# A change to a kernel

A Trainium2 kernel in raw Bass. Each change is traced through the code before it is run; then its result is given, and at the end why.

## The inputs

The reference program's inputs, by name, type and shape:

~~~text
x: float32 [6250, 128]
src: int32 [200000]
dst: int32 [200000]
edge_attr_32: float32 [200000, 32]
L0_gnn_W1: float32 [128, 128]
L0_gnn_b1: float32 [128]
L0_gnn_W2: float32 [128, 128]
L0_gnn_b2: float32 [128]
L1_gnn_W1: float32 [160, 128]
L1_gnn_b1: float32 [128]
L1_gnn_W2: float32 [256, 128]
L1_gnn_b2: float32 [128]
~~~

## The kernel

This version passes the check below. Parts that the changes do not touch are left out, as marked.

~~~python
import itertools
from contextlib import ExitStack
import concourse.bass as bass
from concourse import mybir
F32 = mybir.dt.float32
F32R = mybir.dt.float32r
BF16 = mybir.dt.bfloat16
F16 = mybir.dt.float16
I32 = mybir.dt.int32
ALU = mybir.AluOpType
ACT = mybir.ActivationFunctionType
AX = mybir.AxisListType
P = 128
N = 6250
E = 200000
D = 128
DE = 32
GB = 4
NG = 13
NB = GB * NG
NP = NB * P
GN = GB * P
TC = 4
CE = TC * P
SLOTS = 8
HALF = SLOTS // 2
NCH = 392
NT = NCH * TC
EP = NT * P
# ... lines 30 to 36 left out
STRIP = 256
# ... lines 38 to 40 left out
STRIPS = -(-NW // SW)
LAST_WIDTH = TARGETS - (STRIPS - 1) * STRIP
STORED = STRIPS - 2
# ... lines 44 to 55 left out
SB = (N + P - 1) // P
RANGES = 24
RT = 32
DT = RANGES * RT
ROW_WORDS = DE + 2
RANGE_ROWS = P * SB
PERM_ROWS = RANGES * RANGE_ROWS + DT * P
TILE_GROUPS = [(0, 8), (8, 16), (16, 24), (24, RT)]
RANK_BATCH = 4
RANKS_BEFORE_STARTS = 14
OWN_EDGE = 8192.0
UNIT_TILES = [4, 3] * 7
DU = len(UNIT_TILES)
LO_UNITS = 4
LO_PARTS = -(-DU // LO_UNITS)
LO_BLOCKS = sum(UNIT_TILES[:LO_UNITS])
LO_TURNED_AT = (7, DU + 10)
LO_LOADED_AT = ({DU - 4: (0, 1), DU - 2: (2,), DU: (3,)}, {2 * DU - 1: (0, 1), 2 * DU: (2,), 2 * DU + 1: (3,)})
FIRST_TURN = DT // (SLOTS * TC)
PAIRS = RANGES // 2
# ... lines 76 to 78 left out
LAST_CHUNKS = (TURNS - FIRST_TURN) * SLOTS - (PAIRS - 1) * PAIR_CHUNKS
MESSAGE_CHUNKS = (PAIRS - 1) * PAIR_CHUNKS + LAST_CHUNKS
PAIR_STEPS = PAIR_UNITS + 2
# ... lines 82 to 87 stand in the diff
SPLITS += (NW - len(SPLITS)) * [(1, 1)]
VISITS = [sum(k) for k in SPLITS]
# ... lines 90 to 97 left out
WIDE_BLOCKS = 2
WIDE_SLOTS = 4
APPLIED = [(STRIPS - 1, STRIPS - 2)] + [(k, k + 1) for k in range(0, STORED - 1, 2)] + [(STORED - 1,)]
PIECES = [(a, min(a + WIDE_BLOCKS, SB)) for a in range(0, SB, WIDE_BLOCKS)]
LAST_PIECES = [(a, min(a + 2 * WIDE_BLOCKS, SB)) for a in range(0, SB, 2 * WIDE_BLOCKS)]
HALF_BLOCKS = 24
WIDENED_BY = ["dve" if p % 2 == 0 else "act" for p in range(len(PIECES))]
# ... lines 105 to 107 left out
assert NP >= SB * P - 1 + P and TARGETS < SB * P and EP >= E and NCH % SLOTS == 0 and NT % (2 * HT) == 0
assert STRIPS % 2 == 1 and LAST_WIDTH % W == 0 and len(VISITS) == NW and KEYS <= 512 and SB == 12 * SEGS + 1 and STRIP % P == 0
# ... lines 110 to 115 stand in the diff
    with ExitStack() as ctx:
        def sb(name, shape, dt=F32):
# ... lines 118 to 120 left out
        def sem(name):
            return ctx.enter_context(nc.semaphore(name))
        tables = [nc.dram_tensor(f"table{k}", (NP, D), F32, kind="Internal").ap() for k in range(3)]
        tiles_dram = nc.dram_tensor("tiles", (2, NT), I32, kind="Internal").ap()
        starts_dram = nc.dram_tensor("starts_of_nodes", (NP, 1), I32, kind="Internal").ap()
        own_dram = nc.dram_tensor("own", (P, NP), F32, kind="Internal").ap()
        permuted = nc.dram_tensor("permuted", (PERM_ROWS, ROW_WORDS), I32, kind="Internal").ap()
        lo_dram = nc.dram_tensor("block_lows", (2, SB * P), BF16, kind="Internal").ap()
# ... lines 129 to 139 left out
        ident_bf = sb("ident_bf", [P, P], BF16)
# ... lines 141 to 150 left out
        agg = sb("agg", [P, NP])
# ... lines 152 to 155 left out
        region_a = sb("region_a", [P, SB * STRIP])
# ... lines 157 to 163 left out
        used = [0]
        def carve(columns, dt=F32):
            a = used[0]
            used[0] += columns
            assert used[0] <= SB * STRIP
            return region_a[:, a:a + columns].bitcast(dt)
# ... lines 170 to 174 left out
        hot_hi = carve(HT * NB, BF16).rearrange("p (s t n) -> p s t n", s=2, t=HT)
        tile_min = carve(NT, I32)
        tile_max = carve(NT, I32)
        rows_i = carve(CQ * CE, I32)
        assert VB * 4 * P <= SB * STRIP
        split_edges = region_a[:, 0:VB * 2 * P].rearrange("p (v k e) -> p v k e", v=VB, k=2)
        used[0] = 0
# ... lines 182 to 188 stand in the diff
        block_dst = [carve(SB) for _ in range(2)]
# ... lines 190 to 195 stand in the diff
        x1 = region_b[:, 0:NB * D].rearrange("p (b d) -> p b d", d=D)
        a = SB * P
        blank = region_b[:, a:a + SB * ROW_WORDS].bitcast(I32)
        a += SB * ROW_WORDS
# ... lines 200 to 256 left out
        lo_turned = per_node[:, 0:P // 2].bitcast(BF16)
# ... lines 258 to 267 left out
        zero_bf = sb("zero_bf", [P, P], BF16)
# ... lines 269 to 282 left out
        normed, tab, own = by_node(pair(0)), by_node(pair(2)), by_node(pair(4))
# ... lines 284 to 286 left out
        ps_sum = [ps("ps_sum0", [P, 512]), ps("ps_sum1", [P, 512])]
        ps_extra = ps("ps_extra", [P, 512])
        pre_banks = ps("pre_banks", [P, 1024])
        ps_pre = [pre_banks[:, k * 512:(k + 1) * 512] for k in range(2)]
        pre_halves = pre_banks[:].rearrange("p (k h c) -> p k h c", k=2, h=2)
        ps_turn = ps("ps_turn", [P, 512])
# ... lines 293 to 300 left out
        x_loaded = sem("x_loaded")
# ... lines 302 to 327 left out
        rows_staged = [sem("rows_staged_0"), sem("rows_staged_1")]
        scattered = [sem(f"scattered_{j}") for j in range(2)]
# ... lines 330 to 334 left out
        G = {k: sem(f"node_{k}") for k in (
            "stats", "moments", "std", "normed", "turned", "sums", "back", "x1",
            "feat", "products", "tab", "biased", "own_turned", "own", "part", "rest", "h2")}
# ... lines 338 to 340 left out
        own_stored = sem("own_stored")
        own_restored = sem("own_restored")
        C = {k: sem(f"count_{k}") for k in ("hot", "built", "evacuated", "stored_a", "stored_b", "loaded_a", "loaded_b")}
        applied = [sem("applied_0"), sem("applied_1")]
        widened = {k: sem(f"widened_{k}") for k in ("dve", "act")}
        consumed = sem("consumed")
        strip_added = [sem("strip_added_0"), sem("strip_added_1")]
        flag_ready = sem("flag_ready")
# ... lines 349 to 354 stand in the diff
                "idx_a", "idx_b", "onehot", "summed", "added") + every * ("x_onehot", "x_summed", "x_added")}
        full_passes = [gather_sems(f"full_{n}") for n in range(2)]
        msg_pass = gather_sems("msg", True, 1)
        attr_loaded = [sem("attr_loaded_a"), sem("attr_loaded_b")]
# ... lines 359 to 361 left out
        B = {k: sem(f"block_{k}") for k in ("landed_0", "landed_1", "staged", "prepared", "turned", "lo_turned", "lo_evicted", "lo_stored", "lo_loaded_0",
# ... lines 363 to 369 left out
        def widened_upto(k, p, engine):
            return k * WIDENED_BY.count(engine) + WIDENED_BY[:p].count(engine)
        def blocks_of(g):
            return slice(g * GB, min((g + 1) * GB, SB))
        def group(n, g):
            return g + n * NG
        def tables_stored(engine, n):
            for q in range(2):
                engine.wait_ge(tab_stored[q], 16 * ((NG + 1 - q) // 2) * (n + 1))
# ... lines 379 to 383 left out
        def unit_tiles(u):
            first = sum(UNIT_TILES[:u])
# ... lines 386 to 425 left out
        def _(sp):
# ... lines 427 to 443 left out
            sp.dma_start(tile_min, tiles_dram[0:1, :].to_broadcast([P, NT])).then_inc(tiles_moved, 16)
            sp.dma_start(tile_max, tiles_dram[1:2, :].to_broadcast([P, NT])).then_inc(tiles_moved, 16)
            sp.dma_start(agg[:], t["x_nodes"].rearrange("p b d -> p (b d)")).then_inc(x_loaded, 16)
# ... lines 447 to 451 left out
            for j in range(TC):
                sp.dma_start(edge_w[DE * j:DE * (j + 1), j, :], t["L1_gnn_W1"][D:D + DE, :]).then_inc(message_inputs_loaded, 16)
# ... lines 454 to 459 left out
            def store_table(n):
                table = tables[n].rearrange("(g b p) d -> g p b d", b=GB, p=P)
                for g in range(NG):
                    sp.wait_ge(G["tab"], group(n, g) + 1)
                    sp.dma_start(table[g], messages_of[:, g * GB:(g + 1) * GB] if n == 2 else tab[g % 2]
                                 ).then_inc(tab_stored[g % 2], 16)
# ... lines 466 to 475 stand in the diff
                            sp.wait_ge(rows_added, k * PAIR_CHUNKS + (i * SLOTS + HALF * h + HALF + 2))
                            load_attributes(k * PAIR_TURNS + (i + 1), h)
                            if (i, h) == (1, 0) and not last:
                                sp.wait_ge(B["prepared"], k * 2 + 1)
                                sp.sem_inc(held["sp"], 1)
                                sp.wait_ge(B["staged"], k * PAIR_UNITS + DU)
                                load_blocks(k + 1, 0)
                    if not last:
                        sp.wait_ge(B["prepared"], k * 2 + 2)
                        sp.sem_inc(held["sp"], 1)
                        sp.wait_ge(B["staged"], k * PAIR_UNITS + PAIR_UNITS)
# ... lines 487 to 496 stand in the diff
            def load_edges(e, messages=False):
                def load_indices(at, h):
                    sp.dma_start(idx[:, h], t["src_t"][:, bass.ds(at * (SLOTS * TC) + h * HALF * TC, HALF * TC)]
# ... lines 500 to 502 left out
                with sp.Fori(0, TURNS) as i:
                    for h in range(2):
                        if messages:
                            sp.wait_ge(e["added"], i * SLOTS + HALF * (h + 1))
                            sp.dma_start(attr[:, h * HALF:(h + 1) * HALF],
                                         t["attr_t"][:, bass.ds(i * SLOTS + h * HALF, HALF)]
                                         ).then_inc(attr_loaded[h], 16)
                    for h in range(2):
                        for s in range(h * HALF, (h + 1) * HALF, e["apart"]):
# ... lines 512 to 514 left out
                    sp.wait_ge(e["idx_" + "ab"[h]], TURNS * 16 + 16)
                    sp.sem_inc(held["sp"], 1)
            def full(n):
# ... lines 518 to 539 stand in the diff
                load_mixed()
            with sp.If(flagged > 0):
                load_edges(msg_pass, True)
            rows_out = out.rearrange("(g b p) d -> g p b d", b=GB, p=P)
# ... lines 544 to 549 left out
        def _(pool):
# ... lines 551 to 584 left out
            def stage(r):
                pool.dma_start(edge_rows_of[:, r % 2], t["edge_cols"][:, r * RT:(r + 1) * RT].rearrange("p t c -> p (t c)")
                               ).then_inc(rows_staged[r % 2], 16)
            def scatter(r, pace=lambda k: None):
                pool.wait_ge(ranked, r + 1)
                pool.wait_ge(rows_staged[r % 2], 16 * (r // 2 + 1))
                for k in range(RT):
                    if k == RT // 2 and 1 <= r < RANGES - 1:
                        pool.wait_ge(scattered[(r - 1) % 2], ((r - 1) // 2 + 1) * RT * 16)
                        stage(r + 1)
                    pace(k)
                    nc.gpsimd.indirect_dma_start(
                        permuted, bass.IndirectOffsetOnAxis(ap=slot_of_edge[:, r * RT + k:r * RT + k + 1], axis=0),
                        edge_rows_of[:, r % 2, k * ROW_WORDS:(k + 1) * ROW_WORDS], None,
                    ).then_inc(scattered[r % 2], 16)
            def beside_windows(i):
                pool.wait_ge(C["evacuated"], BANKS + window_at(i, PACED[0] * RT))
            def beside_pieces(i):
                pieces = ((len(APPLIED) - 1) * len(PIECES) + len(LAST_PIECES)) * i // (PACED[1] * RT)
# ... lines 604 to 610 stand in the diff
            mixed = mixed_of(pool)
            with pool.If(mixed < 1):
                tiles = t["dst_rows"].rearrange("r q (t e) -> (r q t) e", e=P)
                for q, blocks in enumerate(SEARCHES):
                    pool.wait_ge(tiles_found, q + 1)
                    for b in blocks:
                        nc.gpsimd.indirect_dma_start(
                            node_tiles[:, b].bitcast(I32), None, tiles,
                            bass.IndirectOffsetOnAxis(ap=tile_of_i[:, b:b + 1], axis=0)).then_inc(node_tiles_gathered[q // 3], 16)
            pool.wait_ge(starts_moved, 16)
            for b in range(VB):
                nc.gpsimd.indirect_dma_start(
                    visit_start[:, b:b + 1], None, starts_dram,
                    bass.IndirectOffsetOnAxis(ap=visit_plan[:, 0, b:b + 1], axis=0)).then_inc(starts_gathered, 16)
            pool.wait_ge(visit_rows_ready, 1)
            for b in range(VB):
                nc.gpsimd.indirect_dma_start(
                    visit_edges[:, b].rearrange("p k e -> p (k e)"), None, t["edge_rows"],
                    bass.IndirectOffsetOnAxis(ap=visit_row[:, b:b + 1], axis=0)).then_inc(visits_gathered, 16)
            pool.wait_ge(blanked, 16 * (RANGES + 1))
            def full(n):
                tables_stored(pool, n)
                pool.wait_ge(G["own"], NG * (n + 1))
# ... lines 634 to 638 left out
            for n in range(3):
                for r in range(PHASED[n]):
                    scatter(next(ranges), lambda k: beside_phase(n, r * RT + k))
                if n == 0:
# ... lines 643 to 645 left out
                    flagged = pool.value_load(flag[0:1, 0:1], min_val=0, max_val=1)
# ... lines 647 to 663 left out
        def _(pe):
            mm = nc.tensor.matmul
# ... lines 666 to 703 left out
            def turn(to, of):
# ... lines 705 to 707 left out
            def node_phase(n):
                def turned(g):
# ... lines 710 to 714 left out
                    turn(turn_bank[g % 2], lambda b: normed[g % 2][:, b]).then_inc(G["turned"], 1)
                def products(g):
                    k = group(n, g)
                    pe.wait_ge(G["feat"], k + 1)
                    if g >= 2:
                        pe.wait_ge(G["tab"], k - 1)
# ... lines 721 to 724 left out
                def own_turned(g):
                    k = group(n, g)
                    pe.wait_ge(G["biased"], k + 1)
                    if g >= 2:
                        pe.wait_ge(G["own"], k - 1)
                    turn(own_bank[g % 2], lambda b: own[g % 2][:, b]).then_inc(G["own_turned"], 1)
                def back(g):
                    if g >= 2:
                        pe.wait_ge(G["x1"], g - 1)
                    turn(own_bank[g % 2], lambda b: agg[:, g * GN + b * P:g * GN + (b + 1) * P]).then_inc(G["back"], 1)
                if n == 2:
                    pe.wait_ge(G["sums"], 2)
                    back(0)
                    back(1)
                if n != 1:
                    turned(0)
                for g in range(NG):
# ... lines 742 to 747 stand in the diff
                        turned(g + 1)
                if n < 2:
                    own_turned(NG - 1)
            def sum_chunk(e, i, s, lhs):
                c = i * SLOTS + s
                if e["every"]:
                    more = pe.value_load(chunk_window[0:1, 1, bass.ds(c, 1)], min_val=0, max_val=NP // CW)
# ... lines 755 to 807 left out
            def apply_wide(k, p):
                a, b = pieces_of(k)[p]
                slot = (k * len(PIECES) + p) % WIDE_SLOTS
                engine = WIDENED_BY[p]
# ... lines 812 to 866 left out
            flagged = pe.value_load(flag[0:1, 0:1], min_val=0, max_val=1)
# ... lines 868 to 874 left out
            def messages_mixed():
# ... lines 876 to 898 left out
                def turn_lows(k, r):
                    pe.wait_ge(B["prepared"], k * 2 + r + 1)
                    pe.wait_ge(B["lo_evicted"], k * 2 + r + 1)
                    mm(ps_turn[0:SB, 0:P], block_lo[r][:, 0:SB], ident_bf[:], start=True, stop=True).then_inc(B["lo_turned"], 1)
# ... lines 903 to 927 left out
                def pair_of(k, chunks, last):
                    for u in range(PAIR_STEPS):
# ... lines 930 to 939 left out
                            block_sums(k, u - 2)
                        if u == LO_TURNED_AT[0]:
# ... lines 942 to 954 stand in the diff
            with pe.If(flagged > 0):
                pe.sem_inc(msg_pass["summed"], 2)
                with pe.Fori(0, TURNS) as i:
                    edge_turn(msg_pass, i, True)
            for g in range(NG):
                pe.wait_ge(fin["free"], max(g, 1))
                for b in range(GB):
# ... lines 962 to 968 left out
        def _(act):
# ... lines 970 to 973 left out
            with act.If(mixed < 1):
# ... lines 975 to 979 left out
                for q, blocks in enumerate(SEARCHES):
                    act.wait_ge(node_tiles_gathered[q // 3], 16 * (len(blocks) if q == 3 else SEARCHES[2][-1] + 1))
                    for b in blocks:
                        nc.scalar.activation(node_tiles[:, b], node_tiles[:, b].bitcast(I32), ACT.Sign, bias=node_half[:, b:b + 1], scale=-1.0,
# ... lines 984 to 989 stand in the diff
                    act.wait_ge(G["moments"], m + 1)
                    nc.scalar.activation(std[:, g % 2], moments[:, g % 2, :, 1], ACT.Sqrt, bias=eps[:]).then_inc(G["std"], 1)
                def features(g):
# ... lines 993 to 997 left out
                    if g >= 2:
                        act.wait_ge(G["products"], group(n, g) - 1)
                    nc.scalar.activation(feat[g % 2], agg[:, g * GN:(g + 1) * GN] if n == 1 else turn_bank[g % 2][:], ACT.Relu
                                         ).then_inc(G["feat"], 1)
                    if n == 2:
                        nc.scalar.activation(h2[:, g * GN:(g + 1) * GN], turn_bank[g % 2][:], ACT.Relu).then_inc(G["h2"], 1)
                def part(g, j):
                    k = group(n, g)
                    if n:
                        hold(G["tab"], k + 1)
                        blocks = blocks_of(g)
                        nc.scalar.activation(halves[:, blocks, 0], tab[g % 2][:, 0:blocks.stop - blocks.start], ACT.Copy).then_inc(G["part"], 1)
# ... lines 1010 to 1012 left out
                    else:
                        hold(G["tab"], k + 1)
                    of = (upper(tab[g % 2]), upper(rest[0]), rest[1])[j]
                    nc.scalar.activation(parts[:, g * GB:(g + 1) * GB, j], of, ACT.Copy).then_inc(G["part"], 1)
# ... lines 1017 to 1022 stand in the diff
                if n == 1:
                    features(1)
                for g in range(NG):
                    if n != 1 and g + 1 < NG:
                        std_of(g + 1)
# ... lines 1028 to 1033 stand in the diff
                        part(done, 0)
                        own_columns(done)
                        if n == 0:
# ... lines 1037 to 1046 left out
            def evacuate(strip):
                for j, w in enumerate(windows_of(strip)):
                    hold(C["built"], built_at(visits_upto(w + 1)))
                    nc.scalar.activation(
                        counts[strip % 2][:, :, j * W:j * W + W],
                        count_banks[w % BANKS][:, 0:KEYS].rearrange("p (d h) -> p h d", h=SB), ACT.Copy,
                        accum_out=row_sums[:, w:w + 1]).then_inc(C["evacuated"], 1)
            def strip_begins(strip):
                if strip >= 2:
                    act.wait_ge(applied[strip % 2], strip // 2)
                    act.wait_ge(C["stored_" + "ab"[strip % 2]], strip // 2 * 16)
# ... lines 1058 to 1062 left out
            def load_strips(k, half):
                first = half_pieces(k - 1)
# ... lines 1065 to 1071 left out
                act.dma_start(count_pair[:, 0:len(APPLIED[k]), a:b].rearrange("p s h d -> p s (h d)"),
                              counts_dram[strips, :, a * STRIP:b * STRIP].rearrange("s p c -> p s c")
                              ).then_inc(C["loaded_" + "ab"[half]], 16)
            def shared(n):
                if n == 0:
                    act.wait_ge(sums_cleared, 1)
                    act.sem_inc(C["evacuated"], BANKS)
# ... lines 1079 to 1083 left out
                else:
                    act.wait_ge(C["stored_a"], 16 * len(range(0, STORED, 2)))
                    act.wait_ge(C["stored_b"], 16 * len(range(1, STORED, 2)))
                    for k in range(len(APPLIED)):
# ... lines 1088 to 1092 left out
                        if k + 1 < len(APPLIED):
                            load_strips(k + 1, 1)
            act.wait_ge(blanked, 16 * (RANGES + 1))
            node_phase(0)
            shared(0)
            act.wait_ge(flag_ready, 4)
            flagged = act.value_load(flag[0:1, 0:1], min_val=0, max_val=1)
# ... lines 1100 to 1119 stand in the diff
                        act.wait_ge(B[f"lo_loaded_{i % 2}"], (k * 2 + r) * 32 + i // 2 * 16)
                    if sourced is not None:
                        act.wait_ge(B["source"], sourced)
                    first, end = i * LO_BLOCKS * P, min((i + 1) * LO_BLOCKS, SB) * P
                    act.dma_start(spread_lo[:, first:end], lo_dram[r:r + 1, first:end].to_broadcast([P, end - first])
                                  ).then_inc(B[f"lo_loaded_{i % 2}"], 16)
# ... lines 1126 to 1128 left out
                def stage_attr(k, u):
                    b0, n = unit_tiles(u % DU)
                    if u % DU == 0:
                        act.wait_ge(B[f"landed_{u // DU}"], k * 16 + 16)
                    nc.scalar.activation(unit_attr[u % 2][:, 0:n * DE].rearrange("p (b c) -> p b c", c=DE),
                                         landed[u // DU][:, b0:b0 + n, 0:DE].bitcast(F32), ACT.Copy).then_inc(B["staged"], 1)
                def take_attr(k, u):
# ... lines 1136 to 1138 left out
                    nc.scalar.activation(attr_turned[u % 2][0:n * DE, :], banks[u % 3][0:n * DE, 0:P], ACT.Copy
                                         ).then_inc(B["attr"], 1)
# ... lines 1141 to 1145 left out
                def pair_of(k, chunks, last):
                    for u in range(PAIR_STEPS):
# ... lines 1148 to 1158 left out
                        if u == LO_TURNED_AT[0] + 1:
                            store_lows(k, 1)
                        for i in LO_LOADED_AT[0].get(u, ()):
                            load_lows(k, 1, i, k * PAIR_UNITS + (min(LO_UNITS * (i + 1), DU) + 1))
                        if u == LO_TURNED_AT[1] + 1 and not last:
                            store_lows(k + 1, 0)
# ... lines 1165 to 1176 stand in the diff
                pair_of(PAIRS - 1, LAST_CHUNKS, True)
                act.wait_ge(msg_pass["added"], SLOTS + MESSAGE_CHUNKS)
                act.wait_ge(B["added"], RANGES + 1)
# ... lines 1180 to 1191 left out
        def _(dve):
            v = nc.vector
            steps = [0]
            def link(ins):
                steps[0] += 1
                ins.then_inc(dve_did, 1)
                dve.wait_ge(dve_did, steps[0])
# ... lines 1199 to 1245 left out
            def slots_of(last):
                rank, slot, over = slot_f
                first = last + 1 - RANK_BATCH
# ... lines 1249 to 1377 left out
            def mean_and_variance(a, n, g):
                m = g + NG * (n // 2)
                for b in range(GB):
                    v.bn_stats(stats[:, b], a[:, g * GN + b * P:g * GN + (b + 1) * P]).then_inc(G["stats"], 1)
                dve.wait_ge(G["stats"], m * GB + GB)
# ... lines 1383 to 1387 left out
            def normalise(a, n, g):
# ... lines 1389 to 1394 left out
                    dve.wait_ge(G["turned"], m - 1)
                for b in range(GB):
# ... lines 1397 to 1402 stand in the diff
                    for b in range(GB):
                        cols = slice(g * GN + b * P, g * GN + (b + 1) * P)
                        last = v.scalar_tensor_tensor(out=region_b[:, cols], in0=own_bank[g % 2][:, b * P:(b + 1) * P],
                                                      scalar=dinv[:, g * GB + b:g * GB + b + 1], in1=h2[:, cols],
# ... lines 1407 to 1409 left out
                def rows_of(g):
# ... lines 1411 to 1414 left out
                    if n == 2:
                        v.tensor_tensor(messages_of[:, blocks], nodes, msg_b[:, None, :].to_broadcast([P, GB, D]),
                                        ALU.add).then_inc(G["tab"], 1)
# ... lines 1418 to 1422 left out
                    v.tensor_tensor(tab[g % 2], nodes, scale.unsqueeze(2).to_broadcast([P, GB, D]), ALU.mult).then_inc(G["tab"], 1)
                    dve.wait_ge(G["tab"], k + 1)
                def add_bias(g):
# ... lines 1426 to 1428 left out
                    for b in range(GB):
                        last = v.scalar_tensor_tensor(out=own[g % 2][:, b], in0=bias_row[:], scalar=root[:, g * GB + b:g * GB + b + 1],
                                                      in1=tab[g % 2][:, b], op0=ALU.mult, op1=ALU.add)
                    last.then_inc(G["biased"], 1)
                def rests(g):
# ... lines 1434 to 1440 left out
                    for j in range(PARTS - 1):
# ... lines 1442 to 1446 left out
                        v.tensor_tensor(rest[j], whole, upper(whole), ALU.subtract).then_inc(G["rest"], 1)
                if n == 0:
                    dve.wait_ge(x_loaded, 16)
# ... lines 1450 to 1456 left out
                else:
# ... lines 1458 to 1462 left out
                    for g in range(NG + 1):
# ... lines 1464 to 1466 left out
                            mean_and_variance(a, n, g + 1)
                        if g:
# ... lines 1469 to 1474 stand in the diff
                            rests(g - 1)
                if n < 2:
                    dve.wait_ge(G["part"], parts_upto(n, NG))
            def edge_turn(e, i, messages=False):
# ... lines 1479 to 1488 left out
                def add(s):
                    c = i * SLOTS + s
                    at = i * SLOTS + s
                    if e["every"]:
                        more = dve.value_load(chunk_window[0:1, 1, bass.ds(at, 1)], min_val=0, max_val=NP // CW)
                        with dve.If(more > 0):
                            a = dve.value_load(chunk_window[0:1, 2, bass.ds(at, 1)], min_val=0, max_val=NCH * (NP // CW))
                            v.tensor_copy(iota_x[:], iota)
                            dve.drain()
                            with dve.Fori(0, more) as k:
                                v.tensor_scalar(iota_x[:], iota_x[:], float(CW), None, ALU.add)
                                dve.drain()
# ... lines 1501 to 1525 left out
            def one_hots(windows):
                for u in range(-(-visits_upto(windows[0]) // UNIT), -(-visits_upto(windows[-1] + 1) // UNIT)):
# ... lines 1528 to 1533 left out
                    v.tensor_tensor(hot_key(u)[:, :, 0:n], iota_key[:, None, 0:n].to_broadcast([P, UNIT // SIDE, n, SIDE]),
                                    keys[:, :, None, :].to_broadcast([P, UNIT // SIDE, n, SIDE]), ALU.is_equal
                                    ).then_inc(C["hot"], 1)
            def add_applied(k):
                dve.wait_ge(consumed, k * len(PIECES) + len(pieces_of(k)))
                if k == 0:
                    last, whole = (bass.ds(strip * STRIP, n) for strip, n in zip(APPLIED[0], (LAST_WIDTH, STRIP)))
                    v.tensor_tensor(agg[:, last], agg[:, last], ps_node[:, 0:LAST_WIDTH], ALU.add)
                    v.tensor_tensor(agg[:, whole], agg[:, whole], ps_node[:, STRIP:2 * STRIP], ALU.add).then_inc(strip_added[0], 1)
                    dve.drain()
                else:
                    add_bank(APPLIED[k][0], k % 2, len(APPLIED[k]) * STRIP)
            def add_strip(strip, width=STRIP):
                buf = strip % 2
                dve.wait_ge(applied[buf], strip // 2 + 1)
                add_bank(strip, buf, width)
            def add_bank(strip, buf, width):
                cols = bass.ds(strip * STRIP, width)
                bank = ps_feat if buf else ps_node
# ... lines 1553 to 1559 stand in the diff
                    for strip in range(STRIPS):
# ... lines 1561 to 1570 stand in the diff
                                add_applied(k - 1)
                            if WIDENED_BY[p] == "dve":
                                widen(dve, k, p)
                    add_applied(len(APPLIED) - 1)
                dve.wait_ge(C["evacuated"], NW + BANKS)
                dve.drain()
            def full(n):
# ... lines 1578 to 1580 left out
                dve.wait_ge(own_stored, 16 * (n + 1))
# ... lines 1582 to 1585 left out
                dve.drain()
# ... lines 1587 to 1617 left out
            for b in range(VB):
                dve.wait_ge(visits_turned, b + 1)
                v.tensor_copy(visit_lo[:, b * P:(b + 1) * P], ps_sum[b % 2][:, 0:P])
                v.tensor_scalar(visit_keys[:, b * P:(b + 1) * P], ps_sum[b % 2][:, P:2 * P], 1024.0, -1024.0, ALU.min, ALU.max).then_inc(visits_copied, 1)
# ... lines 1622 to 1625 left out
            flagged = verdict()
# ... lines 1627 to 1630 left out
            with dve.If(flagged < 1):
                shared(1)
            with dve.If(flagged > 0):
                full(1)
# ... lines 1635 to 1657 stand in the diff
                                            ].unsqueeze(2).to_broadcast([P, TC, CW]), ALU.is_equal).then_inc(e["onehot"], 1)
                def add(k, c, base):
                    dve.wait_ge(e["summed"], k * PAIR_CHUNKS + c + 3)
                    dve.wait_ge(e["added"], k * PAIR_CHUNKS + c + SLOTS)
                    w = agg[:, bass.ds(base, CW)]
                    v.tensor_tensor(w, w, ps_sum[0][:, 0:CW], ALU.add).then_inc(e["added"], 1)
                def add_range(k, r, chunks_added):
# ... lines 1665 to 1669 left out
                    dve.drain()
                def source(k, u):
                    first, n = (a * P for a in unit_tiles(u % DU))
# ... lines 1673 to 1677 left out
                def target(k, u):
                    b0, n = unit_tiles(u % DU)
                    dve.wait_ge(B["summed"], k * PAIR_UNITS + u + 1)
                    v.tensor_tensor(target_hot[u % 2][:, 0:n * P].rearrange("p (j n) -> p j n", n=P),
                                    iota[:, None, :].to_broadcast([P, n, P]),
                                    block_dst[u // DU][:, b0:b0 + n].unsqueeze(2).to_broadcast([P, n, P]), ALU.is_equal).then_inc(B["target"], 1)
# ... lines 1684 to 1688 left out
                def pair_of(k, chunks, last):
                    added = 0
                    for u in range(PAIR_STEPS):
# ... lines 1692 to 1709 left out
                        if u == PREPARED_AT[0]:
                            prepare(k, 1)
                        if u == PREPARED_AT[1] and not last:
# ... lines 1713 to 1719 stand in the diff
                with dve.Fori(0, PAIRS - 1) as k:
                    pair_of(k, PAIR_CHUNKS, False)
# ... lines 1722 to 1724 left out
            with dve.If(flagged < 1):
# ... lines 1726 to 1733 left out
            for g in range(NG):
                rows_of, sums, t_ = node_bank[g % 2], own_bank[g % 2], tab[g % 2]
                dve.wait_ge(fin["multiplied"], g + 1)
                v.tensor_tensor(t_, sums[:].rearrange("p (b d) -> p b d", b=GB),
                                inv_count[:, g * GB:(g + 1) * GB].unsqueeze(2).to_broadcast([P, GB, D]), ALU.mult).then_inc(fin["steps"], 1)
                dve.wait_ge(fin["steps"], g * 3 + 1)
                v.tensor_tensor(t_, rows_of[:].rearrange("p (b d) -> p b d", b=GB), t_, ALU.add).then_inc(fin["steps"], 1)
                dve.wait_ge(fin["steps"], g * 3 + 2)
                dve.sem_inc(fin["free"], 1)
                v.tensor_tensor(t_, t_, bias_row[:, None, :].to_broadcast([P, GB, D]), ALU.add).then_inc(fin["steps"], 1)
# ... lines 1744 to 1748 left out
def kernel(**inputs):
# ... lines 1750 to 1759 left out
    attr = np.zeros((EP, DE), np.float32)
# ... lines 1761 to 1772 left out
    constants = np.concatenate([np.eye(P), np.tile(np.arange(P), (P, 1)), np.arange(P)[:, None],
                                RANGES * RANGE_ROWS + np.arange(P * RT).reshape(P, RT), np.tile(np.arange(KEYS), (P, 1)),
# ... lines 1775 to 1794 left out
~~~

## The check

Each version is built for the chip and then run in the instruction-level simulator with its race detector on. The run must end, and the outputs must be finite and agree with the reference within bounds. A version can fail by a data race, a semaphore race, a deadlock, NaN or inf, wrong values, a read of memory that it has not written, or a refusal by the build. The simulator fills memory that was never written with NaN and refuses most reads of bytes that still belong to an earlier tile.

## Change 1, to the kernel above

~~~diff
--- before.py
+++ after.py
@@ -82,6 +82,7 @@
 PREPARED_AT = (5, DU + 8)
 PACED = (14, 7)
 PHASED = (1, 1, 1)
+FIRST_LOWS_AT = (4, 7, 9)
 KEYS = W * SB
 half_visits = list(FIRST_HALVES) + [k for n, k in HALF_RUNS for _ in range(n)]
 SPLITS = [tuple(half_visits[k:k + 2]) for k in range(0, len(half_visits), 2)] + [(k,) for n, k in WHOLE_RUNS for _ in range(n)]
@@ -110,6 +111,7 @@
 assert SEG % BANKS == 0
 assert DT % (SLOTS * TC) == 0 and LAST_CHUNKS % SLOTS == 0 and RANGES % 2 == 0 and DU % 2 == 0 and sum(UNIT_TILES) == SB and RT % 2 == 0
 assert DT * P >= RANGE_ROWS
+assert RANGES % 2 == 0 and LO_BLOCKS * P * 2 <= RT * ROW_WORDS * 4
 assert all((b - a) * SB <= 512 for a, b in TILE_GROUPS) and RT * P < OWN_EDGE and RANGES % RANK_BATCH == 0
 assert sum(PACED) + sum(PHASED) == RANGES and P % UNIT == 0
 def build(nc, t, out):
@@ -182,7 +184,7 @@
         counts = [carve(SB * STRIP // 2, BF16).rearrange("p (h d) -> p h d", h=SB) for _ in range(2)]
         count_pair = region_a[:].bitcast(BF16).rearrange("p (s h d) -> p s h d", s=2, h=SB)
         used[0] = 0
-        h2 = carve(NP)
+        h2 = region_a[:, SB * STRIP - NP:SB * STRIP]
         attr = carve(SLOTS * P).rearrange("p (s d) -> p s d", s=SLOTS)
         landed = [carve(SB * ROW_WORDS, I32).rearrange("p (b c) -> p b c", c=ROW_WORDS) for _ in range(2)]
         block_lo_i = carve(SB, I32)
@@ -190,6 +192,8 @@
         block_lo = [carve((SB + 1) // 2, BF16) for _ in range(2)]
         unit_attr = [carve(max(UNIT_TILES) * DE) for _ in range(2)]
         message_rows = carve(NT - DT, I32)
+        x_first = -(-(NP - SB * STRIP // 2) // P) * P
+        assert used[0] <= SB * STRIP - NP and 0 < x_first < NP
         parts = region_b[:].bitcast(BF16).rearrange("p (h k d) -> p h k d", h=NB, k=PARTS)
         visit_edges = region_a[:, VB * 2 * P:VB * 4 * P].bitcast(I32).rearrange("p (v k e) -> p v k e", v=VB, k=2)
         node_tiles = region_b[:, 0:SB * P].rearrange("p (b e) -> p b e", b=SB)
@@ -349,6 +353,7 @@
         sums_cleared = sem("sums_cleared")
         full_ready = sem("full_ready")
         dense_done = sem("dense_done")
+        agg_cleared = sem("agg_cleared")
         def gather_sems(name, every=True, apart=HALF):
             gathered = [sem(f"gathered_{s}_{name}") for s in range(SLOTS // apart)]
             return {"every": every, "apart": apart, "gathered": gathered} | {k: sem(f"{k}_{name}") for k in (
@@ -466,10 +471,10 @@
             def load_blocks(k, j):
                 sp.dma_start(landed[j], permuted[bass.ds(k * (2 * RANGE_ROWS) + j * RANGE_ROWS, RANGE_ROWS), :].rearrange("(p b) c -> p b c", p=P)
                              ).then_inc(B[f"landed_{j}"], 16)
+            def load_attributes(turn, h):
+                sp.dma_start(attr[:, h * HALF:(h + 1) * HALF],
+                             t["attr_t"][:, bass.ds((turn + FIRST_TURN) * SLOTS + h * HALF, HALF)]).then_inc(attr_loaded[h], 16)
             def load_mixed():
-                def load_attributes(turn, h):
-                    sp.dma_start(attr[:, h * HALF:(h + 1) * HALF],
-                                 t["attr_t"][:, bass.ds((turn + FIRST_TURN) * SLOTS + h * HALF, HALF)]).then_inc(attr_loaded[h], 16)
                 def load_pair(k, turns, last):
                     for i in range(turns):
                         for h in range(2):
@@ -487,10 +492,6 @@
                         load_blocks(k + 1, 1)
                 for j in range(2):
                     sp.wait_ge(scattered[j], RANGES // 2 * RT * 16)
-                for j in range(2):
-                    load_blocks(0, j)
-                for h in range(2):
-                    load_attributes(0, h)
                 with sp.Fori(0, PAIRS - 1) as k:
                     load_pair(k, PAIR_TURNS, False)
                 load_pair(PAIRS - 1, LAST_CHUNKS // SLOTS - 1, True)
@@ -518,22 +519,46 @@
                 sp.wait_ge(full_ready, n + 1)
                 sp.dma_start(agg[:], own_dram).then_inc(own_restored, 16)
                 load_edges(full_passes[n])
+            def store_own(n):
+                sp.wait_ge(G["own"], NG * (n + 1))
+                sp.dma_start(own_dram, agg[:]).then_inc(own_stored, 16)
+            def counts_stored():
+                sp.wait_ge(C["stored_a"], 16 * len(range(0, STORED, 2)))
+                sp.wait_ge(C["stored_b"], 16 * len(range(1, STORED, 2)))
+            x_columns = t["x_nodes"].rearrange("p b d -> p (b d)")
+            def load_most_of_x():
+                sp.dma_start(h2[:, x_first:], x_columns[:, x_first:]).then_inc(x_loaded, 16)
             for n in range(2):
                 store_table(n)
                 sp.wait_ge(G["biased"], NG * (n + 1))
                 load_bias(("L0_gnn_b2", "L1_gnn_b2")[n])
-                sp.wait_ge(G["own"], NG * (n + 1))
-                sp.dma_start(own_dram, agg[:]).then_inc(own_stored, 16)
                 if n == 0:
+                    store_own(n)
                     sp.wait_ge(flag_ready, 4)
                     flagged = sp.value_load(flag[0:1, 0:1], min_val=0, max_val=1)
                 with sp.If(flagged > 0):
+                    if n:
+                        store_own(n)
                     full(n)
+                    if n:
+                        sp.wait_ge(dense_done, 2)
+                        counts_stored()
+                        load_most_of_x()
+            with sp.If(flagged < 1):
+                pairs = len(APPLIED) - 1
+                for engine in ("dve", "act"):
+                    sp.wait_ge(widened[engine], widened_upto(pairs - 1, len(PIECES), engine))
+                load_most_of_x()
             sp.wait_ge(dense_done, 2)
-            sp.wait_ge(C["stored_a"], 16 * len(range(0, STORED, 2)))
-            sp.wait_ge(C["stored_b"], 16 * len(range(1, STORED, 2)))
-            sp.dma_start(h2, t["x_nodes"].rearrange("p b d -> p (b d)")).then_inc(x_loaded, 16)
+            counts_stored()
+            sp.dma_start(h2[:, 0:x_first], x_columns[:, 0:x_first]).then_inc(x_loaded, 16)
+            sp.wait_ge(rows_staged[1], 16 * 2)
+            load_blocks(0, 0)
             sp.dma_start(message_rows, t["src_t"][:, DT:NT]).then_inc(message_inputs_loaded, 16)
+            load_blocks(0, 1)
+            with sp.If(flagged < 1):
+                for h in range(2):
+                    load_attributes(0, h)
             store_table(2)
             tables_stored(sp, 2)
             with sp.If(flagged < 1):
@@ -604,7 +629,7 @@
                 if pieces:
                     pool.wait_ge(consumed, pieces)
             def beside_phase(n, i):
-                pool.wait_ge(G["tab"], group(n, i * NG // (PHASED[n] * RT)) + 1)
+                pool.wait_ge(G["tab"], group(n, i * (NG - 2 * (n == 2)) // (PHASED[n] * RT)) + 1)
             stage(0)
             stage(1)
             pool.wait_ge(loaded, 16 * N_LOADS)
@@ -742,6 +767,9 @@
                     if n == 2 and g + 2 < NG:
                         back(g + 2)
                     products(g)
+                    if n == 2 and g == FIRST_LOWS_AT[1]:
+                        pe.wait_ge(B["prepared"], 1)
+                        mm(ps_sum[0][0:SB, 0:P], block_lo[0][:, 0:SB], ident_bf[:], start=True, stop=True).then_inc(B["lo_turned"], 1)
                     if n < 2 and g:
                         own_turned(g - 1)
                     if n != 1 and g + 1 < NG:
@@ -942,13 +970,13 @@
                             turn_lows(k, 1)
                         if u == LO_TURNED_AT[1] and not last:
                             turn_lows(k + 1, 0)
-                turn_lows(0, 0)
                 pe.wait_ge(B["msgs"], 2)
                 products_of(0, 0)
                 with pe.Fori(0, PAIRS - 1) as k:
                     pair_of(k, PAIR_CHUNKS, False)
                 pair_of(PAIRS - 1, LAST_CHUNKS, True)
             node_phase(2)
+            pe.wait_ge(B["lo_evicted"], 2)
             pe.wait_ge(message_inputs_loaded, 16 * (TC + 1))
             with pe.If(flagged < 1):
                 messages_mixed()
@@ -984,6 +1012,13 @@
                                              accum_out=starts[:, 2, b:b + 1]).then_inc(searched, 1)
             act.wait_ge(degree_ready, 1)
             nc.scalar.activation(root[:], degree[:], ACT.Sqrt).then_inc(root_ready, 1)
+            def store_lows(k, r, first=False):
+                act.wait_ge(B["lo_turned"], k * 2 + r + 1)
+                if not first:
+                    act.wait_ge(B["lo_stored"], (k * 2 + r) * 16)
+                nc.scalar.activation(lo_turned, ps_sum[0][0:SB, 0:P] if first else ps_turn[0:SB, 0:P], ACT.Copy).then_inc(B["lo_evicted"], 1)
+                act.wait_ge(B["lo_evicted"], k * 2 + r + 2)
+                act.dma_start(lo_dram[r].rearrange("(b e) -> b e", e=P), lo_turned).then_inc(B["lo_stored"], 16)
             def node_phase(n):
                 def std_of(g):
                     m = g + NG * (n // 2)
@@ -1017,6 +1052,10 @@
                 def own_columns(g):
                     hold(G["own_turned"], group(n, g) + 1)
                     nc.scalar.activation(agg[:, g * GN:(g + 1) * GN], own_bank[g % 2][:], ACT.Copy).then_inc(G["own"], 1)
+                def clear(g):
+                    act.wait_ge(G["back"], g + 1)
+                    nc.scalar.activation(agg[:, g * GN:(g + 1) * GN].rearrange("p (b d) -> p b d", b=GB),
+                                         zero_bf[:, None, :].to_broadcast([P, GB, D]), ACT.Copy).then_inc(agg_cleared, 1)
                 if n != 1:
                     std_of(0)
                 features(0)
@@ -1028,6 +1067,9 @@
                     if n == 2:
                         if g + 1 < NG:
                             features(g + 1)
+                        clear(g)
+                        if g == FIRST_LOWS_AT[2]:
+                            store_lows(0, 0, True)
                         continue
                     done = g if n else g - 1
                     if done >= 0:
@@ -1100,20 +1142,13 @@
             node_phase(1)
             with act.If(flagged < 1):
                 shared(1)
-            act.wait_ge(x_loaded, 32)
+            act.wait_ge(x_loaded, 48)
+            act.sem_inc(B["lo_evicted"], 1)
             node_phase(2)
             act.wait_ge(G["h2"], NG)
             def messages_mixed():
                 banks = [ps_node, ps_feat, ps_sum[1]]
                 act.sem_inc(B["msgs"], 2)
-                act.sem_inc(B["lo_evicted"], 1)
-                def store_lows(k, r, stored=True):
-                    act.wait_ge(B["lo_turned"], k * 2 + r + 1)
-                    if stored:
-                        act.wait_ge(B["lo_stored"], (k * 2 + r) * 16)
-                    nc.scalar.activation(lo_turned, ps_turn[0:SB, 0:P], ACT.Copy).then_inc(B["lo_evicted"], 1)
-                    act.wait_ge(B["lo_evicted"], k * 2 + r + 2)
-                    act.dma_start(lo_dram[r].rearrange("(b e) -> b e", e=P), lo_turned).then_inc(B["lo_stored"], 16)
                 def load_lows(k, r, i, sourced=None):
                     act.wait_ge(B["lo_stored"], (k * 2 + r) * 16 + 16)
                     if sourced is not None or i >= 2:
@@ -1165,12 +1200,12 @@
                         for i in LO_LOADED_AT[1].get(u, ()):
                             if not last:
                                 load_lows(k + 1, 0, i, k * PAIR_UNITS + (DU + min(LO_UNITS * (i + 1), DU) + 1))
-                for j in range(2):
-                    act.wait_ge(scattered[j], RANGES // 2 * RT * 16)
-                store_lows(0, 0, False)
-                for i in range(LO_PARTS):
+                stage_attr(0, 0)
+                act.wait_ge(scattered[0], RANGES // 2 * RT * 16)
+                load_lows(0, 0, 0)
+                act.wait_ge(scattered[1], RANGES // 2 * RT * 16)
+                for i in range(1, LO_PARTS):
                     load_lows(0, 0, i)
-                stage_attr(0, 0)
                 message(0, 0)
                 with act.Fori(0, PAIRS - 1) as k:
                     pair_of(k, PAIR_CHUNKS, False)
@@ -1397,6 +1432,15 @@
                     last = v.tensor_scalar(normed[g % 2][:, b], a[:, g * GN + b * P:g * GN + (b + 1) * P],
                                            moments[:, g % 2, b, 0:1], rstd[:, g % 2, b:b + 1], ALU.subtract, ALU.mult)
                 last.then_inc(G["normed"], 1)
+            def prepare(k, r):
+                dve.wait_ge(B[f"landed_{r}"], k * 16 + 16)
+                v.tensor_single_scalar(block_lo_i, landed[r][:, :, DE], P - 1, ALU.bitwise_and)
+                v.tensor_tensor(block_dst[r], landed[r][:, :, DE + 1],
+                                range_base[:, bass.ds(k * 2 + r, 1)].to_broadcast([P, SB]), ALU.subtract)
+                dve.drain()
+                v.tensor_copy(block_lo[r][:, 0:SB], block_lo_i)
+                dve.drain()
+                dve.sem_inc(B["prepared"], 1)
             def node_phase(n):
                 def add_x(g):
                     dve.wait_ge(G["back"], g + 1)
@@ -1469,6 +1513,8 @@
                             rows_of(g - 1)
                             if n == 0:
                                 add_bias(g - 1)
+                        if n and g == FIRST_LOWS_AT[0]:
+                            prepare(0, 0)
                         if g + 1 < NG:
                             normalise(a, n, g + 1)
                         if g and n == 0:
@@ -1553,7 +1599,6 @@
                 v.tensor_tensor(agg[:, cols], agg[:, cols], bank[:, 0:width], ALU.add).then_inc(strip_added[buf], 1)
                 dve.drain()
             def shared(n):
-                dve.wait_ge(own_stored, 16 * (n + 1))
                 if n == 0:
                     dve.sem_inc(strip_added[0], 1)
                     dve.sem_inc(strip_added[1], 1)
@@ -1561,10 +1606,13 @@
                         windows = windows_of(strip)
                         for j in range(0, len(windows), SEG):
                             one_hots(windows[j:j + SEG])
+                        if strip == 1:
+                            dve.wait_ge(own_stored, 16)
                         if strip:
                             add_strip(strip - 1)
                     add_strip(STRIPS - 1, LAST_WIDTH)
                 else:
+                    dve.wait_ge(G["own"], 2 * NG)
                     for k in range(len(APPLIED)):
                         for p in range(len(pieces_of(k))):
                             if k and p == STRIP_ADDED_AT:
@@ -1635,23 +1683,14 @@
             dve.drain()
             dve.sem_inc(G["sums"], 1)
             dve.sem_inc(dense_done, 2)
-            dve.wait_ge(x_loaded, 32)
+            dve.wait_ge(x_loaded, 48)
             node_phase(2)
-            link(v.memset(agg[:], 0.0))
+            dve.wait_ge(agg_cleared, NG)
             def messages_mixed():
                 e = msg_pass
                 dve.sem_inc(e["added"], SLOTS)
                 dve.sem_inc(B["source"], 1)
                 dve.sem_inc(B["added"], 1)
-                def prepare(k, r):
-                    dve.wait_ge(B[f"landed_{r}"], k * 16 + 16)
-                    v.tensor_single_scalar(block_lo_i, landed[r][:, :, DE], P - 1, ALU.bitwise_and)
-                    v.tensor_tensor(block_dst[r], landed[r][:, :, DE + 1],
-                                    range_base[:, bass.ds(k * 2 + r, 1)].to_broadcast([P, SB]), ALU.subtract)
-                    dve.drain()
-                    v.tensor_copy(block_lo[r][:, 0:SB], block_lo_i)
-                    dve.drain()
-                    dve.sem_inc(B["prepared"], 1)
                 def hot(k, c):
                     v.tensor_tensor(onehot[:, c % 2, :, 0:CW], iota[:, None, 0:CW].to_broadcast([P, TC, CW]),
                                     dst_rel[:, bass.ds((k * PAIR_CHUNKS + (FIRST_TURN * SLOTS + c)) * TC, TC)
@@ -1713,7 +1752,6 @@
                             dve.wait_ge(B["target"], k * PAIR_UNITS + DU)
                             prepare(k + 1, 0)
                     add_range(k, 1, added)
-                prepare(0, 0)
                 hot(0, 0)
                 products_in(0, 0)
                 products_in(0, 1)
~~~

### Trace

1. Hunks in order.
- `FIRST_LOWS_AT = (4, 7, 9)` and a size assert on `LO_BLOCKS`.
- `h2` moves to the tail of `region_a`; the carves shift down; `x_first` and an assert are added.
- New semaphore `agg_cleared`.
- SP: `load_attributes` is hoisted, and the first block and attribute loads leave `load_mixed`.
- SP: `store_own(1)` is flagged-only, x is loaded in two parts (`x_loaded` reaches 48), and the block loads sit behind `rows_staged[1]`.
- Pool: phase 2 pacing uses 11 groups.
- PE: the first low transpose goes to `ps_sum[0]` at g=7; there is a wait on `lo_evicted` 2.
- ACT: `store_lows` is hoisted, `clear(g)` zeroes `agg`, the first lows are stored at g=9, and scattered waits are split.
- DVE: `prepare` is hoisted and called at g=4; `own_stored` waits move or vanish; the memset of `agg` is replaced by a wait.

2. Layout. SB = 49, so `region_a` has 49*256 = 12544 columns, and NP = 6656. `h2` is columns 5888 to 12544. Carves: attr 1024, landed 2*49*34 = 3332 (4356), block_lo_i 49 (4405), block_dst 98 (4503), block_lo 50 (4553), unit_attr 256 (4809), message_rows 1568-768 = 800 (5609). 5609 <= 5888 holds. `x_first` = ceil((6656-6272)/128)*128 = 384, so `h2[:, 384:]` starts at column 6272, exactly the second half of `count_pair`. The other assert is 14*128*2 = 3584 <= 32*34*4 = 4352. All pass.

3. Can the early x load overwrite counts still in use? `count_pair` as bf16 `(s h d)` puts s=1 at columns 6272 up. The last entry of `APPLIED` is `(STORED-1,)`, one strip, and `load_strips` fills only `0:len(APPLIED[k])`, so it uses s=0. SP waits `widened_upto(pairs - 1, len(PIECES), engine)`, which is every piece of the entries before the last, on both engines. ACT passes `stored_a` and `stored_b` before its applies, so those store DMAs are behind its widened counts as well. The remaining 384 columns lie in the lower half and wait for `dense_done` and `counts_stored()`. No overlap.

4. `x_loaded` counts. The agg load gives 16; exactly one of the flagged branches gives the next 16; the low part gives the last. DVE waits 16 early, when only the first DMA exists, and both DVE and ACT wait 48, the full total, so partial counts from two loads in flight cannot satisfy it. In the flagged branch SP waits `dense_done` 2 after `full(1)`; DVE increments it before its own wait on x, so there is no cycle.

5. Does anything still need `own_stored` 32 when unflagged? `shared(1)` now waits `G["own"], 2 * NG`, which covers ACT's writes to `agg`. `full(1)` waits 32 and its store is in the same flagged branch. In `shared(0)` the first write to `agg` is `add_strip(0)` at strip 1, just after `dve.wait_ge(own_stored, 16)`. Every printed waiter is served.

6. Are permuted rows of ranges 0 and 1 complete when `load_blocks(0, j)` reads them? `rows_staged[1]` = 32 means stage(1) and stage(3). stage(3) is issued in scatter(2) after `scattered[1]` reaches 512, so scatter(1) is done; stage(2) came after `scattered[0]` reached 512, so scatter(0) is done. stage(5) is issued in scatter(4), after scatter(3) waited for 32, so no other increment meets the wait. The Trainium skill says a DMA's full increment means that its data landed.
Later scatters still run beside the read. `blocks` are read at `k * (2*RANGE_ROWS) + j * RANGE_ROWS`, and the overflow constant starts at `RANGES * RANGE_ROWS`. The construction of slots is left out, but the layout gives each range its own rows. Many scatters into `permuted` are already in flight without order between them, so disjoint rows are necessary to the kernel anyway.

7. Would SP hang at that wait in the flagged run? The pool's flagged lines are left out. scatter(15) in phase 1 is unconditional in the printed loop and needs `rows_staged[1]` at 128, which requires stages up to 15. Therefore the earlier scatters occur on every path and 32 is reached.

8. `prepare(0, 0)` under `if n and g == ...`: does it run for n=1 too? The enclosing `else` also calls `mean_and_variance`, whose index `g + NG * (n // 2)` and PE's `if n != 1` show that only n = 0 and 2 take it. Hence one call. It waits `landed_0` 16, loaded by SP before `store_table(2)`; SP needs nothing from DVE's phase 2 first. The targets `block_lo_i`, `block_dst`, `block_lo` lie below 5888, free after `dense_done`. `prepared` becomes 1 as before.

9. PE at g=7 waits `prepared` 1, set by DVE at g=4; DVE there needs only PE work up to about group 5. ACT at g=9 waits `lo_turned` 1, issued at PE g=7, which needs features of group 7 already made at ACT g=6. No cycle.

10. Is `ps_sum[0]` free in phase 2? The definitions of `turn_bank`, `node_bank`, `own_bank` are left out. The six other banks (ps_extra, two ps_pre, ps_turn, ps_node, ps_feat) are just enough for the three pairs, but the printed lines do not prove it. This stays a residual risk. On the later side, `pe.wait_ge(B["lo_evicted"], 2)` keeps PE off the bank until ACT has read it. The matmul has the shapes of `turn_lows`.

11. `lo_evicted`: ACT adds 1, the first eviction makes 2, and `store_lows` waits 0+2. `turn_lows(0, 1)` waits 2 and the next `store_lows` waits `lo_stored` 16 and `lo_evicted` 3. Counts match in the unflagged run; in the flagged run PE's wait is also met because all of this is unconditional. `lo_turned` lies in `per_node`, whose other uses are left out.

12. `clear(g)` waits `G["back"] >= g + 1`; back(g) is the last printed reader of that group of `agg` in phase 2, since features read `agg` only for n == 1. PE makes back(0), back(1), then back(g+2) up to 12, so all 13 are cleared. The source `zero_bf` is [128,128] broadcast over GB, legal for an ACT copy into fp32 SBUF. Its fill is left out. DVE waits `agg_cleared` 13 before any add. Removing the `link` leaves the later `dve_did` counts right: `steps` counts at trace time.

13. Message start. `stage_attr(0, 0)` waits `landed_0` and writes `unit_attr[0]`. Of the `scattered` counts, `load_lows(0, 0, 0)` waits only for `scattered[0]`; the new size assert suggests `spread_lo` shares bytes with `edge_rows_of`, where part 0 (3584 bytes) fits in slot 0 (4352). Slot 0 is read by even ranges, all counted in `scattered[0]` = 12*512. The remaining parts wait for `scattered[1]`. The aliasing line is left out, but the split fits it.

14. Attributes: `load_attributes(0, h)` runs once, only unflagged, and `load_pair` continues with i+1, so `attr_loaded` keeps its counts. Pool pacing: the largest index is 31*11//32 = 10, a tab group that is produced without help from the scatter paced in phase 2.

15. No fault follows from the printed lines. The riskiest access is the early x load beside the last strip, closed by the `widened_upto(pairs - 1, ...)` waits and the single-strip last entry. The remaining doubts are the unseen bank map and the bytes of `per_node`. The forecast is a pass.

Verdict before the run: it passes the check (chance of passing: 77 in 100).

### Result

The version failed with a data race.

~~~text
PsumBankConflict: PSUM bank conflict (core 0): PE WRITE(pre_banks) and the earlier DVE READ(pre_banks) both use PSUM bank 4, partitions 0-31, and nothing orders them: the earlier instruction is DVE instruction #1775 and engine PE is only synchronized with DVE instructions through #1774.
Prior Instruction I-31234 : DVE TensorTensor wait:S[node_products]>=38 out=[dt.float32@region_c_set+5632:[[6848, 128], [1, 512]]] in=[dt.float32@pre_banks_set+512:[[1024, 128], [1, 512]], dt.float32@msg_b_set:[[128, 128], [0, 4], [1, 128]]] op=AluOpType.add  update:S[node_tab]++1
Current Instruction I-19872 :  PE Matmult out=[dt.float32@pre_banks_set+512:[[1024, 128], [1, 256]]] in=[dt.float32@edge_w_set+33024:[[512, 64], [1, 256]], dt.float32@region_a_set+802816:[[12544, 64], [1, 128]]] start_tensor_calc=True stop_tensor_calc=True tile_size=(64, 128) tile_position=(64, 0) 
~~~

## Trying a fix

The message sets a PE matmul, reading `edge_w` and column 0 of `region_a` (`attr`) and writing `ps_pre[1]`, against DVE instruction #1775. That instruction waits for products 38, so it is `rows_of(11)` of phase 2, and it raises `G["tab"]` to 38. PE's last printed wait on `G["tab"]` is in `products(12)`, for `k - 1` = 37. Before the change, `turn_lows(0, 0)` waited for `B["prepared"]`, which DVE raised after `node_phase(2)`. The change removed that call and lets `prepare(0, 0)` run at g=4; the new wait on `lo_evicted` follows ACT only. PE must wait for the reads of both pair banks, groups 11 and 12: `G["tab"]` at `3 * NG` = 39. After `node_phase(2)`, one wait serves both message branches and keeps the early lows.

~~~diff
--- before.py
+++ after.py
@@ -977,4 +977,5 @@
                 pair_of(PAIRS - 1, LAST_CHUNKS, True)
             node_phase(2)
+            pe.wait_ge(G["tab"], 3 * NG)
             pe.wait_ge(B["lo_evicted"], 2)
             pe.wait_ge(message_inputs_loaded, 16 * (TC + 1))
~~~

`G["tab"]` rises once per group over three phases, so 39 marks the last DVE read of the product banks, and `rows_of(12)` needs only PE work issued before the new wait, so no cycle arises. Earlier DVE reads of the other banks are covered too. The remaining risk is an order that the late `prepare` also gave ACT or a DMA, over `spread_lo`, `unit_attr` or `per_node`, whose uses are partly left out. That risk is moderate. Chance of passing: 80 in 100.

The patched version passed the check.

The run confirms that `G["tab"]` at 39 orders the message products behind the last DVE reads of both banks; the patched version was not run on a chip. This cures the fault: PE now waits for the reads themselves. The early lows stay. The wait also stands before the flagged branch, where no run tested it alone.

## Why change 1 failed

An engine that rewrites a PSUM bank which another engine reads must be ordered behind the completion of the last read there, by its own wait or through a third engine that waited for that read. A raise by a third engine that has not waited for it, or an earlier raise by the reader, does not give that order.

Before the change, `prepare(0, 0)` came behind all of DVE's phase 2, and its own `dve.drain()` completed the earlier DVE reads before it raised `prepared`. The link on `v.memset(agg[:], 0.0)` stood before it as well, but this order did not rest on the link.

On a chip, the PSUM page says that a PE write and a DVE read in one bank and quadrant at once raise `PSUM_COLLISION` and can corrupt the read; nothing orders these two, so harm is possible (not run).

The trace in hindsight. Step 15 went wrong: "No fault follows from the printed lines." The printed lines show PE's last wait on `G["tab"]` at 37 and no later wait in its `node_phase(2)` or just after it that counts the last two DVE reads. Its list of remaining doubts leaves this out. The removal of the `link` in step 12 is part of the cause: had the link stayed, DVE would have waited for its own memset, and so for its earlier reads, before its `sem_inc(rows_added, 2)`, for which PE waits in `products_of(0, 0)`, and PE would have had the order even with `prepare(0, 0)` moved to g=4.

Step 8 closed on "`prepared` becomes 1 as before". The count is the same, but the event now lies at g=4. `B["msgs"]`, which still stands before `products_of(0, 0)`, is raised by ACT after `G["h2"]`, not after `G["tab"]`.

Step 14 counted the attribute loads but not that they had previously followed `store_table(2)` and `tables_stored(sp, 2)`. Step 10 examined only `ps_sum[0]`; no step took up the banks reused by the first message product.

To carry over. When a change deletes a completion wait or moves a handshake earlier, list the last reads it used to cover, here those of PSUM banks, and find for each an order, direct or through another engine, that still stands between it and the next engine's write there. An unchanged semaphore count does not show that the same work lies behind it.
